# A change to a kernel

A Trainium2 kernel in raw Bass. Each change is traced through the code before it is run; then its result is given, and at the end why.

## The inputs

From the reference program:

~~~python
kernel_name = 'mk_adj_preln_d1_adj_256_a09931'
_drawn_inputs = setup_inputs
def setup_inputs(seed: int = 0):
    np.random.seed(seed)
    _w = jnp.asarray
    def _rec_inputs():
        import jax
        import jax.numpy as jnp
        _gk = jax.random.key(seed)
        x = -0.0006008 + 1.001 * jax.random.normal(jax.random.fold_in(_gk, 1), (8192, 256), jnp.float32)
        _a = jax.random.bernoulli(jax.random.fold_in(_gk, 2), 0.000488281, (8192, 8192))
        adj = _a.astype(jnp.int32)
        return x, adj
    x, adj = _rec_inputs()
    def _L0_gnn_setup():
        import jax, jax.numpy as jnp
        import numpy as np
        N, D_IN, D_OUT = (10000, 256, 256)
        key = jax.random.key(seed)
        k1, k2, k3, k4 = jax.random.split(key, 4)
        def xavier(k, shape, gain=1.414):
            fan_in, fan_out = (shape[0], shape[1])
            bound = gain * np.sqrt(6.0 / (fan_in + fan_out))
            return jax.random.uniform(k, shape, jnp.float32, -bound, bound)
        return {'input': jax.random.normal(k1, (N, D_IN), jnp.float32), 'adj': jax.random.randint(k2, (N, N), 0, 2, jnp.int32), 'M': N, 'W': xavier(k3, (D_IN, D_OUT)), 'b': jnp.zeros((D_OUT,), jnp.float32), 'a': xavier(k4, (D_OUT, 1))}
    _L0_gnn_all = _L0_gnn_setup()
    _L0_gnn_in = {k: v for k, v in _L0_gnn_all.items() if k in ('W', 'b', 'a', )}
    del _L0_gnn_all
    return {
        "x": x,
        "adj": adj,
        "L0_gnn_W": _L0_gnn_in["W"],
        "L0_gnn_b": _L0_gnn_in["b"],
        "L0_gnn_a": _L0_gnn_in["a"],
    }
def setup_inputs(seed=0):
    import zlib
    import numpy as np
    out = dict(_drawn_inputs(seed))
    spreads = {'L0_gnn_b': (0.0, 0.547)}
    factors = {}
    for name, (base, spread) in spreads.items():
        noise = np.random.default_rng([zlib.crc32(name.encode()), seed]).standard_normal(out[name].shape)
        drawn = base * np.exp(spread * noise) if base else spread * noise
        out[name] = jnp.asarray(drawn.astype(out[name].dtype))
    for name, factor in factors.items():
        out[name] = (out[name] * factor).astype(out[name].dtype)
    return out
~~~

## The kernel

This version passes the check below. Parts that the changes do not touch are left out, as marked.

~~~python
import concourse.bass as bass
from concourse import mybir
from contextlib import ExitStack
def gnn_layer(nc: bass.Bass, x: bass.AP, adj: bass.AP, W: bass.AP, b: bass.AP, a: bass.AP, out: bass.AP):
    f32, bf16, i32, u32 = mybir.dt.float32, mybir.dt.bfloat16, mybir.dt.int32, mybir.dt.uint32
    ALU, ACT, AX = mybir.AluOpType, mybir.ActivationFunctionType, mybir.AxisListType
    P = 128
    N, D = x.shape
    T = N // P
    DK = D // P
    HALF = N // 2
    NBLK = 8
    BW = N // NBLK
    BANK = 512
    NB = BW // BANK
    NCH = 4
    CW = BW // NCH
    NF = NCH * 8
    K = 16
    NG = 5
    CAP = NG * P
    LW = K + 2
    TW = D + 2
    ONE, E = D, D + 1
    NEG = -1e30
    EPS = 1e-5
    BATCH = 16
    NBATCH = T // BATCH
    QUAD = 4
    LAG = 2 * NBATCH
    GB = 8
    EXPMASK, MANT, EBIAS = 0x7F800000, 23, 127
    table = nc.dram_tensor("table", (N, TW), f32, kind="Internal").ap()
    erow = nc.dram_tensor("erow", (T, P), f32, kind="Internal").ap()
    x_b = x.rearrange("(n i p) d -> n p i d", p=P, i=BATCH)
# ... lines 36 to 40 left out
    with ExitStack() as ctx:
        def sb(name, shape, dt):
            return ctx.enter_context(nc.sbuf_tensor(name, shape, dt))
        def ps(name, shape, dt=f32):
            return ctx.enter_context(nc.psum_tensor(name, shape, dt))
        def sem(name):
            return ctx.enter_context(nc.semaphore(name))
        ident = sb("ident", [P, P], f32)
# ... lines 49 to 51 left out
        w_sb = sb("w_sb", [P, DK, D], f32)
        bias = sb("bias", [P, D], f32)
        avec = sb("avec", [P, D], f32)
# ... lines 55 to 75 left out
        which = sb("which", [P, 2, NG, K], f32)
# ... lines 77 to 91 left out
        rden = sb("rden", [P, 1], f32)
        xt = sb("xt", [P, 2, D], f32)
        ot = sb("ot", [P, 2, D], f32)
        xb = sb("xb", [P, 2, BATCH * D], f32)
        xrows = xb[:, :, :].rearrange("p b (i d) -> p b i d", d=D)
        stats = sb("stats", [P, BATCH, 6], f32)
        msum = sb("msum", [P, BATCH], f32)
        mdif = sb("mdif", [P, BATCH], f32)
        var = sb("var", [P, BATCH], f32)
        std = sb("std", [P, BATCH], f32)
        rstd = sb("rstd", [P, BATCH], f32)
        nmr = sb("nmr", [P, BATCH], f32)
        h = sb("h", [P, 2, D], f32)
        hT = sb("hT", [P, 2, D], f32)
        zb = sb("zb", [P, 2, D], f32)
        th = sb("th", [P, 2, D], f32)
        junk = sb("junk", [P, D], f32)
        stage = sb("stage", [P, 2, QUAD, TW], f32)
        hsum = sb("hsum", [P, 2, QUAD], f32)
        escore = sb("escore", [P, 2, QUAD], f32)
        epen = sb("epen", [P, 2, QUAD], f32)
        escores = sb("escores", [P, T], f32)
# ... lines 114 to 120 left out
        tiles = sb("tiles", [1, T], i32)
# ... lines 122 to 125 left out
        pT = [ps(f"pT{p}", [P, BANK]) for p in range(2)]
        pz = [ps(f"pz{p}", [P, BANK]) for p in range(2)]
# ... lines 128 to 135 left out
        x_in = [sem(f"x_in{p}") for p in range(2)]
        var_ready = sem("var_ready")
        std_ready = sem("std_ready")
        rstd_ready = sem("rstd_ready")
        h_ready = [sem(f"h_ready{p}") for p in range(2)]
        hT_psum = [sem(f"hT_psum{p}") for p in range(2)]
        hT_ready = [sem(f"hT_ready{p}") for p in range(2)]
        z_psum = [sem(f"z_psum{p}") for p in range(2)]
        z_staged = [sem(f"z_staged{p}") for p in range(2)]
        zb_ready = [sem(f"zb_ready{p}") for p in range(2)]
        th_ready = [sem(f"th_ready{p}") for p in range(2)]
        dotted = [sem(f"dotted{p}") for p in range(2)]
        staged = sem("staged")
        stored = sem("stored")
        stage_free = [sem(f"stage_free{p}") for p in range(2)]
# ... lines 151 to 197 left out
        NL = T // GB
        NQ = T // 4
        NCONST = 10 + NBLK
        block = ctx.enter_context(nc.Block())
        def steps(engine, step, scans):
# ... lines 203 to 219 left out
            step(T // 2 - 1, 1, scanning=False, ahead=0)
        def free(m):
            return m + 1
        def ready(m):
            return m + 2
        def free2(n):
            return n + 1
        def ready2(n):
            return n + 3
        def after(k, par):
            return (k, 1) if par == 0 else (k + 1, 0)
        def before(k, par):
            return (k, 0) if par == 1 else (k - 1, 1)
        @block.sync
        def _(sp):
            sp.dma_start(w_sb[:, :, :], W.rearrange("(k p) d -> p k d", p=P)).then_inc(params_in, 16)
            sp.dma_start(bias[:, :], b.partition_broadcast(P)).then_inc(params_in, 16)
            sp.dma_start(avec[:, :], a.rearrange("d o -> (o d)").partition_broadcast(P)).then_inc(params_in, 16)
            with sp.Fori(0, T // 2) as k:
                for par in range(2):
                    for i in range(2):
                        sp.wait_ge(adj_free[par][i], free(k))
                        sp.dma_start(adj_sb[:, par, i, :],
                                     adj_t[bass.ds(2 * k + par, 1), i, :, :].rearrange("o p c -> (o p) c"))\
                          .then_inc(adj_in[par][i], 16)
            sp.wait_ge(list_ready, 1)
            count = sp.value_load(ntiles[0:1, 0:1], min_val=0, max_val=T)
            with sp.If(count > 0):
                for par in range(2):
                    sp.wait_ge(ot_out[par], 16 * (T // 2))
                sp.wait_ge(et_ready, 1)
                sp.dma_start(erow[:, :], eT[:, :]).then_inc(erow_out, 16)
                sp.wait_ge(erow_out, 16)
                sp.sem_inc(g_stored, 1)
                with sp.Fori(0, count) as r:
                    tile = sp.value_load(tiles[0:1, bass.ds(r, 1)], min_val=0, max_val=T - 1)
                    sp.wait_ge(g_stored, free(r))
                    sp.dma_start(g_mask_i, adj[bass.ds(tile * P, P), :]).then_inc(g_adj, 16)
                    sp.dma_start(g_w_f, erow.rearrange("t p -> (t p)").partition_broadcast(P)).then_inc(g_e, 16)
                    sp.dma_start(xt[:, 0, :], x[bass.ds(tile * P, P), :]).then_inc(g_x, 16)
                    for g in range(NL):
                        if g >= 2:
                            sp.wait_ge(g_mm[1], NQ // 2 * r + g - 1)
                        sp.dma_start(g_tab[g % 2], table_g[g]).then_inc(g_table[g % 2], 16)
                    sp.wait_ge(g_ot, r + 1)
                    sp.dma_start(out[bass.ds(tile * P, P), :], ot[:, 0, :]).then_inc(g_out, 16)
                    sp.wait_ge(g_out, 16 * (r + 1))
                    sp.sem_inc(g_stored, 1)
        @block.gpsimd
        def _(pool):
            for q in range(2):
                pool.sem_inc(stage_free[q], 1)
            nc.gpsimd.memset(ident[:, :], 0.0).then_inc(gconst, 1)
            nc.gpsimd.memset(shifts[:, :, :], 0.0).then_inc(gconst, 1)
            for par in range(2):
                pool.dma_start(xrows[:, par, :, :], x_b[par]).then_inc(x_in[par], 16)
            nc.gpsimd.memset(ones[:, :], 1.0).then_inc(gconst, 1)
            nc.gpsimd.memset(stage[:, :, :, ONE], 1.0).then_inc(consts, 1)
            nc.gpsimd.memset(slots[:, :, :, :], 0.0).then_inc(consts, 1)
            nc.gpsimd.iota(lists[:, :, K + 1], pattern=[[0, T]], base=1, channel_multiplier=1,
# ... lines 280 to 288 left out
            nc.gpsimd.iota(tord[:, :], pattern=[[-1, T]], base=T, channel_multiplier=0,
                           allow_small_or_imprecise_dtypes=True).then_inc(consts, 1)
            pool.wait_ge(gconst, 3)
            nc.gpsimd.affine_select(out=ident[:, :], in_=ident[:, :], compare_op=ALU.not_equal, fill=1.0,
                                    base=0, pattern=[[-1, P]], channel_multiplier=1).then_inc(consts, 1)
# ... lines 294 to 299 left out
            for n in range(NBATCH):
                for q in range(BATCH // QUAD):
                    g = n * (BATCH // QUAD) + q
                    pool.wait_ge(staged, g + 1)
                    pool.dma_start(table_q[g], stage[:, g % 2, :, :]).then_inc(stored, 16)
                    pool.wait_ge(stored, 16 * (g + 1))
                    pool.sem_inc(stage_free[g % 2], 1)
                if n + 2 < NBATCH:
                    for u in range(2):
                        pool.wait_ge(h_ready[u], ready(BATCH // 2 * (n + 1) - 1))
                    pool.dma_start(xrows[:, n % 2, :, :], x_b[n + 2]).then_inc(x_in[n % 2], 16)
            last_row = pool.alloc_register("last_row")
            pool.reg_mov(last_row, N - 1)
            def gather(k, par):
                n = 2 * k + par
                pool.wait_ge(idx_ready, n + 1)
                pool.wait_ge(acc_ready, free2(n))
                pool.sem_inc(gathering, 1)
                for g in range(NG):
                    pool.indirect_dma_start(
                        out=slots[:, par, g, :], out_offset=None, in_=table[:, :],
                        in_offset=bass.IndirectOffsetOnAxis(ap=idx[:, par, g:g + 1], axis=0),
                        bounds_check=last_row, oob_is_err=False).then_inc(gathered[par], 16)
                for g in range(NG):
                    last = nc.gpsimd.tensor_scalar(back[:, par, g, :], number[:, :], owner[:, par, g:g + 1], None,
                                                   op0=ALU.is_equal)
                last.then_inc(back_ready, 1)
            with pool.Fori(0, T // 2) as k:
                gather(k, 0)
                gather(k, 1)
        @block.scalar
        def _(act):
            for par in range(2):
                for i in range(2):
                    act.sem_inc(adj_free[par][i], 1)
            def scan(k, par, halves=(0, 1)):
                for i in halves:
                    act.wait_ge(adj_in[par][i], 16 * (k + 1))
                    act.wait_ge(mask_free[par][i], free(k))
                    nc.scalar.activation(mask[:, par, i, :], adj_sb[:, par, i, :], ACT.Relu,
                                         accum_out=halfdeg[:, i, bass.ds(2 * k + par, 1)])\
                      .then_inc(adj_free[par][i], 1)
            def relu(d, bp, hf, j):
                m, u = 4 * (4 * d + 2 * bp + hf) + j // 2, j % 2
                act.wait_ge(hT_psum[u], free(m))
                i = 8 * hf + j
                nc.scalar.activation(h[:, u, :], xrows[:, bp, bass.ds(i, 1), :].rearrange("p o d -> p (o d)"),
                                     ACT.Relu, scale=rstd[:, bass.ds(i, 1)],
                                     bias=nmr[:, bass.ds(i, 1)]).then_inc(h_ready[u], 1)
            def stage_z(d, bp, hf, j):
                m, u, q = 4 * (4 * d + 2 * bp + hf) + j // 2, j % 2, j // 4
                act.wait_ge(z_psum[u], ready(m))
                if j % 4 == 0:
                    act.wait_ge(stage_free[q], free(4 * d + 2 * bp + hf))
                nc.scalar.copy(stage[:, q, j % 4, 0:D], pz[u][:, 0:D]).then_inc(z_staged[u], 1)
            def tanh(d, bp, hf, j):
                m, u, q = 4 * (4 * d + 2 * bp + hf) + j // 2, j % 2, j // 4
                act.wait_ge(zb_ready[u], ready(m))
                act.wait_ge(dotted[u], free(m))
                nc.scalar.activation(th[:, u, :], zb[:, u, :], ACT.Tanh,
                                     accum_out=hsum[:, q, j % 4:j % 4 + 1]).then_inc(th_ready[u], 1)
            for u in range(2):
                act.sem_inc(h_ready[u], 1)
                act.sem_inc(z_staged[u], 1)
                act.sem_inc(th_ready[u], 1)
            with act.Fori(0, NBATCH // 2) as d:
                for bp in range(2):
                    act.wait_ge(var_ready, 2 * d + bp + 1)
                    nc.scalar.activation(std[:, :], var[:, :], ACT.Sqrt).then_inc(std_ready, 1)
                    act.wait_ge(rstd_ready, 2 * d + bp + 1)
                    with act.Fori(0, 2) as hf:
                        relu(d, bp, hf, 0)
                        relu(d, bp, hf, 1)
                        for j in range(8):
                            stage_z(d, bp, hf, j)
                            if j + 2 < 8:
                                relu(d, bp, hf, j + 2)
                            tanh(d, bp, hf, j)
                    scan(2 * d + bp, 0)
                    scan(2 * d + bp, 1)
            def load_x(k, par):
                act.wait_ge(ot_ready, free2(2 * k + par))
                act.dma_start(xt[:, par, :], x_t[bass.ds(2 * k + par, 1), :, :].rearrange("o p d -> (o p) d"))\
                   .then_inc(xt_in[par], 16)
            def store(k, par):
                act.wait_ge(ot_ready, ready2(2 * k + par))
                act.dma_start(out_t[bass.ds(2 * k + par, 1), :, :].rearrange("o p d -> (o p) d"), ot[:, par, :])\
                   .then_inc(ot_out[par], 16)
            def step(k, par, first=False, scanning=True, ahead=3):
                if scanning:
                    scan(k + LAG // 2 + 1, par, [0])
                act.wait_ge(arg_ready, 2 * k + par + 1)
                nc.scalar.activation(wt[:, par, :], arg[:, :], ACT.Exp).then_inc(wt_ready, 1)
                if scanning:
                    scan(k + LAG // 2 + 1, par, [1])
                if not first:
                    store(*before(k, par))
                load_x(k, par)
# ... lines 398 to 401 left out
            for par in range(2):
                act.wait_ge(ot_out[par], 16 * (T // 2))
            act.wait_ge(list_ready, 1)
            count = act.value_load(ntiles[0:1, 0:1], min_val=0, max_val=T)
            with act.If(count > 0):
                with act.Fori(0, count) as r:
                    act.wait_ge(g_nmax, r + 1)
                    nc.scalar.activation(g_w_f, g_w_f, ACT.Exp, bias=nmax[:, :],
                                         accum_out=den[:, :]).then_inc(g_w, 1)
        @block.tensor
        def _(pe):
# ... lines 413 to 419 left out
            pe.wait_ge(params_in, 48)
            def pack(k, par, halves=(0, 1)):
                for i in halves:
                    pe.wait_ge(adj_free[par][i], ready(k))
                    if i == 0:
                        pe.wait_ge(packed_free[par], free(k))
                    for j in range(NBLK // 2):
                        for n in range(NB):
                            last = nc.tensor.matmul(packed[par][n][:, :], shifts[:, i * NBLK // 2 + j, :],
                                                    mask[:, par, i, j * BW + n * BANK:j * BW + (n + 1) * BANK],
                                                    start=(i == 0 and j == 0), stop=(i == 1 and j == NBLK // 2 - 1))
                    last.then_inc(mask_free[par][i], 1)
            def turn(d, bp, hf, j):
                m, u = 4 * (4 * d + 2 * bp + hf) + j // 2, j % 2
                pe.wait_ge(h_ready[u], ready(m))
                pe.wait_ge(hT_ready[u], free(m))
                for c in range(DK):
                    last = nc.tensor.transpose(pT[u][:, c * P:(c + 1) * P], h[:, u, c * P:(c + 1) * P], ident[:, :])
                last.then_inc(hT_psum[u], 1)
            def project(d, bp, hf, j):
                m, u = 4 * (4 * d + 2 * bp + hf) + j // 2, j % 2
                pe.wait_ge(hT_ready[u], ready(m))
                pe.wait_ge(z_staged[u], free(m))
                for c in range(DK):
                    last = nc.tensor.matmul(pz[u][:, 0:D], hT[:, u, c * P:(c + 1) * P], w_sb[:, c, :],
                                            start=(c == 0), stop=(c == DK - 1))
                last.then_inc(z_psum[u], 1)
            with pe.Fori(0, NBATCH // 2) as d:
                for bp in range(2):
                    with pe.Fori(0, 2) as hf:
                        turn(d, bp, hf, 0)
                        for j in range(8):
                            if j + 1 < 8:
                                turn(d, bp, hf, j + 1)
                            project(d, bp, hf, j)
                    pack(2 * d + bp, 0)
                    pack(2 * d + bp, 1)
            for u in range(2):
                pe.wait_ge(z_staged[u], ready(T // 2 - 1))
            def prefix(n):
                nc.tensor.matmul(end, upto[:, :], found[:, bass.ds(n, 1)], start=True, stop=True).then_inc(end_ready, 1)
            def look_up(k, par, ahead=True):
                n = 2 * k + par
                pe.wait_ge(band_ready, n + 1)
                if ahead:
                    prefix(n + 1)
                for g in range(NG):
                    last = nc.tensor.matmul(found_at[:, g, :], band[:, par, g * P:(g + 1) * P],
                                            lists[:, bass.ds(n, 1), :].rearrange("p o w -> p (o w)"),
                                            start=True, stop=True)
                last.then_inc(found_at_ready, 1)
            def scores_back(k, par):
                n = 2 * k + par
                pe.wait_ge(back_ready, n + 1)
                pe.wait_ge(which_e_ready, n + 1)
                for g in range(NG):
                    last = nc.tensor.matmul(es, back[:, par, g, :], which_e[:, par, g, :],
                                            start=(g == 0), stop=(g == NG - 1))
                last.then_inc(es_ready, 1)
            def max_out(k, par):
                pe.wait_ge(nmax_ready, 2 * k + par + 1)
                for g in range(NG):
                    last = nc.tensor.matmul(nmax_at[:, g:g + 1], band[:, par, g * P:(g + 1) * P], nmax[:, :],
                                            start=True, stop=True)
                last.then_inc(nmax_at_ready, 1)
            def sum_edges(k, par):
                n = 2 * k + par
                pe.wait_ge(wback_ready, n + 1)
                pe.wait_ge(ot_ready, free2(n))
                for g in range(NG):
                    last = nc.tensor.matmul(acc[par][:, 0:D + 1], wback[:, par, g, :], slots[:, par, g, 0:D + 1],
                                            start=(g == 0), stop=(g == NG - 1))
                last.then_inc(acc_ready, 1)
            def step(k, par, first=False, scanning=True, ahead=3):
                scores_back(k, par)
                max_out(k, par)
                if scanning:
                    pack(*after(k + LAG // 2, par))
                sum_edges(k, par)
                if ahead >= 2:
                    look_up(k + 1, par, ahead=(ahead == 3))
            pack(LAG // 2, 0)
            prefix(0)
            for par in range(2):
# ... lines 504 to 510 left out
            with pe.If(count > 0):
                nc.tensor.transpose(pz[0][0:T, 0:P], escores[:, :], ident[:, :]).then_inc(et_psum, 1)
                with pe.Fori(0, count) as r:
                    def products(q):
# ... lines 515 to 517 left out
                        for c in range(4):
                            last = nc.tensor.matmul(acc[0][:, 0:D], g_wTs[q % 2][:, c * P:(c + 1) * P],
                                                    g_tab[g % 2][:, 4 * (q % 2) + c, 0:D],
                                                    start=(q == 0 and c == 0), stop=(q == NQ - 1 and c == 3))
                        last.then_inc(g_mm[q % 2], 1)
                        return last
                    pe.wait_ge(g_w, r + 1)
                    for q in range(NQ):
                        if q >= 2:
                            pe.wait_ge(g_wT[q % 2], NQ // 2 * r + q // 2)
                        for c in range(4):
                            last = nc.tensor.transpose(packed[q % 2][0][:, c * P:(c + 1) * P],
                                                       g_w_f[:, (4 * q + c) * P:(4 * q + c + 1) * P], ident[:, :])
                        last.then_inc(g_tr[q % 2], 1)
                        if q >= 1:
                            products(q - 1)
                    products(NQ - 1)
        @block.vector
        def _(dve):
# ... lines 537 to 545 left out
            def find(k, par):
                dve.wait_ge(mask_free[par][1], ready(k))
                v.tensor_tensor(deg[:, bass.ds(2 * k + par, 1)], halfdeg[:, 0, bass.ds(2 * k + par, 1)],
                                halfdeg[:, 1, bass.ds(2 * k + par, 1)], op=ALU.add)
                chunks = [packed[par][c * CW // BANK][:, c * CW % BANK:c * CW % BANK + CW] for c in range(NCH)]
                for c in range(NCH):
                    v.max(out=vals[:, 0, 8 * c:8 * c + 8], in_=chunks[c])
                v.drain()
                for c in range(NCH):
                    last = v.max_index(out=pos[:, 8 * c:8 * c + 8], in_max=vals[:, 0, 8 * c:8 * c + 8],
                                       in_values=chunks[c])
                last.then_inc(packed_free[par], 1)
            def collect(k, par):
                v.drain()
                v.tensor_single_scalar(expo[:, 0, :], vals[:, 0, :].bitcast(i32), EXPMASK, op=ALU.bitwise_and)
                v.drain()
                v.tensor_tensor(vals[:, 1, :], vals[:, 0, :], expo[:, 0, :].bitcast(f32), op=ALU.subtract)
                v.tensor_tensor(col[:, :], base[:, :, :].rearrange("p c e -> p (c e)"), pos[:, :], op=ALU.subtract)
                v.drain()
                v.tensor_single_scalar(expo[:, :, :], vals[:, :, :].bitcast(i32), MANT, op=ALU.logical_shift_right)
                v.drain()
                for o in range(2):
                    v.scalar_tensor_tensor(key[:, o, :], in0=expo[:, o, :], scalar=-float(BW), in1=col[:, :],
                                           op0=ALU.mult, op1=ALU.add)
                v.drain()
                v.scalar_tensor_tensor(key2[:, :], in0=vals[:, :, :].rearrange("p o f -> p (o f)"), scalar=0.0,
                                       in1=key[:, :, :].rearrange("p o f -> p (o f)"), op0=ALU.is_gt, op1=ALU.mult)
                v.drain()
                v.max(out=top[:, 0:8], in_=key2[:, :])
                v.drain()
                v.match_replace(out=key2[:, :], in_to_replace=top[:, 0:8], in_values=key2[:, :], imm_value=0.0)
                v.drain()
                v.max(out=top[:, 8:16], in_=key2[:, :])
                v.drain()
                v.tensor_scalar(junk16[:, :], top[:, :], 0.0, None, op0=ALU.is_gt, op1=ALU.add,
                                accum_out=found[:, bass.ds(2 * k + par, 1)])
                v.tensor_scalar(lists[:, bass.ds(2 * k + par, 1), 0:K].rearrange("p o s -> p (o s)"), top[:, :],
                                1.0, None, op0=ALU.mult)
                v.drain()
            def copy_hT(d, bp, hf, j):
                m, u = 4 * (4 * d + 2 * bp + hf) + j // 2, j % 2
                dve.wait_ge(hT_psum[u], ready(m))
                dve.wait_ge(z_psum[u], free(m))
                nc.vector.tensor_copy(hT[:, u, :], pT[u][:, 0:D]).then_inc(hT_ready[u], 1)
            def add_bias(d, bp, hf, j):
                m, u, q = 4 * (4 * d + 2 * bp + hf) + j // 2, j % 2, j // 4
                dve.wait_ge(z_staged[u], ready(m))
                dve.wait_ge(th_ready[u], free(m))
                nc.vector.tensor_tensor(zb[:, u, :], stage[:, q, j % 4, 0:D], bias[:, :],
                                        op=ALU.add).then_inc(zb_ready[u], 1)
            def dot_a(d, bp, hf, j):
                m, u, q = 4 * (4 * d + 2 * bp + hf) + j // 2, j % 2, j // 4
                dve.wait_ge(th_ready[u], ready(m))
                nc.vector.scalar_tensor_tensor(junk[:, :], in0=th[:, u, :], scalar=1.0, in1=avec[:, :],
                                               op0=ALU.mult, op1=ALU.mult,
                                               accum_out=escore[:, q, j % 4:j % 4 + 1]).then_inc(dotted[u], 1)
            def scores(d, bp, hf, q):
                nc.vector.drain()
                nc.vector.tensor_scalar(epen[:, q, :], hsum[:, q, :], 0.0, NEG, op0=ALU.is_equal, op1=ALU.mult)
                nc.vector.drain()
                g = 2 * (4 * d + 2 * bp + hf) + q
                nc.vector.tensor_tensor(escores[:, bass.ds(QUAD * g, QUAD)], escore[:, q, :], epen[:, q, :], op=ALU.add)
                nc.vector.tensor_tensor(stage[:, q, :, E], escore[:, q, :], epen[:, q, :],
                                        op=ALU.add).then_inc(staged, 1)
            with dve.Fori(0, NBATCH // 2) as d:
                for bp in range(2):
                    v = nc.vector
                    with dve.Fori(0, BATCH) as i:
                        dve.wait_ge(x_in[bp], 16 * (d + 1))
                        v.bn_stats(out=stats[:, bass.ds(i, 1), :].rearrange("p o s -> p (o s)"),
                                   in_=xrows[:, bp, bass.ds(i, 1), :].rearrange("p o d -> p (o d)"))
                    v.drain()
                    v.tensor_tensor(msum[:, :], stats[:, :, 1], stats[:, :, 4], op=ALU.add)
                    v.tensor_tensor(mdif[:, :], stats[:, :, 1], stats[:, :, 4], op=ALU.subtract)
                    v.tensor_tensor(var[:, :], stats[:, :, 2], stats[:, :, 5], op=ALU.add)
                    v.drain()
                    v.scalar_tensor_tensor(mdif[:, :], in0=mdif[:, :], scalar=0.25, in1=mdif[:, :],
                                           op0=ALU.mult, op1=ALU.mult)
                    v.tensor_scalar(var[:, :], var[:, :], 1.0 / D, EPS, op0=ALU.mult, op1=ALU.add)
                    v.drain()
                    v.tensor_tensor(var[:, :], var[:, :], mdif[:, :], op=ALU.add).then_inc(var_ready, 1)
                    dve.wait_ge(std_ready, 2 * d + bp + 1)
                    v.reciprocal(rstd[:, :], std[:, :])
                    v.drain()
                    v.scalar_tensor_tensor(nmr[:, :], in0=msum[:, :], scalar=-0.5, in1=rstd[:, :],
                                           op0=ALU.mult, op1=ALU.mult).then_inc(rstd_ready, 1)
                    with dve.Fori(0, 2) as hf:
                        copy_hT(d, bp, hf, 0)
                        copy_hT(d, bp, hf, 1)
                        for j in range(8):
                            add_bias(d, bp, hf, j)
                            if j + 2 < 8:
                                copy_hT(d, bp, hf, j + 2)
                            dot_a(d, bp, hf, j)
                            if j % 4 == 3:
                                scores(d, bp, hf, j // 4)
                    for par in range(2):
                        find(2 * d + bp, par)
                        collect(2 * d + bp, par)
            v = nc.vector
            def select(k, par):
                dve.wait_ge(found_at_ready, 2 * k + par + 1)
                v.tensor_tensor(which[:, par, :, :], nth[:, :, :],
                                found_at[:, :, K:K + 1].broadcast_to([P, NG, K]), op=ALU.is_equal)
                v.tensor_copy(owner[:, par, :], found_at[:, :, K + 1])
                v.drain()
                v.tensor_tensor(edge[:, :, :], which[:, par, :, :], found_at[:, :, 0:K], op=ALU.mult)
                v.drain()
                v.tensor_reduce(ekey[:, :], edge[:, :, :], axis=AX.X, op=ALU.add)
                v.drain()
                v.tensor_scalar(idx[:, par, :], ekey[:, :], -1.0, float(N), op0=ALU.mult, op1=ALU.add)\
                 .then_inc(idx_ready, 1)
# ... lines 658 to 689 left out
            def lay_out(k, par):
                v.scalar_tensor_tensor(band[:, par, :], in0=place[:, :], scalar=ends[:, :], in1=begun[:, :],
                                       op0=ALU.is_lt, op1=ALU.mult).then_inc(band_ready, 1)
# ... lines 693 to 709 left out
            def step(k, par, first=False, scanning=True, ahead=3):
                if ahead >= 1:
                    select(*after(k, par))
                score_edges(k, par)
                if not first:
                    finish(*before(k, par))
                row_max(k, par)
                if ahead >= 2:
                    bounds(k + 1, par)
                    begin(k + 1, par)
                less_max(k, par)
                if ahead >= 2:
                    lay_out(k + 1, par)
                if scanning:
                    find(k + LAG // 2, par)
                weigh(k, par)
                if scanning:
                    collect(k + LAG // 2, par)
# ... lines 728 to 786 left out
_INS = ['x', 'adj', 'L0_gnn_W', 'L0_gnn_b', 'L0_gnn_a']
def kernel(**inputs):
# ... lines 789 to 794 left out
    for name in _INS:
        v = _np.ascontiguousarray(inputs[name])
        arrays[f"in_{name}_dram"] = v
        args.append(nc.dram_tensor(f"in_{name}_dram", v.shape, _mybir.dt.from_np(v.dtype), kind="ExternalInput").ap())
    out = nc.dram_tensor("out_dram", args[0].shape, _mybir.dt.float32, kind="ExternalOutput").ap()
# ... lines 800 to 802 left out
~~~

## The check

Each version is built for the chip and then run in the instruction-level simulator with its race detector on. The run must end, and the outputs must be finite and agree with the reference within bounds. A version can fail by a data race, a semaphore race, a deadlock, NaN or inf, wrong values, a read of memory that it has not written, or a refusal by the build. The simulator fills memory that was never written with NaN and refuses most reads of bytes that still belong to an earlier tile. The race detector takes semaphore waits and drains, with what follows from them, as order. Queue order serves between TensorE's matmuls and transposes, except in the row-tile case below; on another engine it does not order a compute instruction's write after an earlier compute instruction's read, whatever the distance. It also counts as data races, when nothing orders them, two engines on one PSUM bank and 32-partition quadrant, reads included; two matmuls from different row tiles of one tiling mode into one bank and quadrant; and two Pool instructions in which different Q7 cores both read or both write the same 16 partitions, the cores being counted from each operand's start partition. A wait on an engine's compute instruction covers its earlier compute instructions. Most reads of SBUF or PSUM bytes last written under another tensor's name are refused, padding included.

## Change 1, to the kernel above

~~~diff
--- before.py
+++ after.py
@@ -24,10 +24,11 @@
     ONE, E = D, D + 1
     NEG = -1e30
     EPS = 1e-5
-    BATCH = 16
+    BATCH = 8
     NBATCH = T // BATCH
+    NPAIR = BATCH // 2
     QUAD = 4
-    LAG = 2 * NBATCH
+    LAG = NBATCH
     GB = 8
     EXPMASK, MANT, EBIAS = 0x7F800000, 23, 127
     table = nc.dram_tensor("table", (N, TW), f32, kind="Internal").ap()
@@ -92,20 +93,19 @@
         rden = sb("rden", [P, 1], f32)
         xt = sb("xt", [P, 2, D], f32)
         ot = sb("ot", [P, 2, D], f32)
-        xb = sb("xb", [P, 2, BATCH * D], f32)
-        xrows = xb[:, :, :].rearrange("p b (i d) -> p b i d", d=D)
+        xb = sb("xb", [P, 2, GB * TW], f32)
+        xrows = xb[:, :, 0:BATCH * D].rearrange("p b (i d) -> p b i d", d=D)
         stats = sb("stats", [P, BATCH, 6], f32)
         msum = sb("msum", [P, BATCH], f32)
         mdif = sb("mdif", [P, BATCH], f32)
         var = sb("var", [P, BATCH], f32)
         std = sb("std", [P, BATCH], f32)
-        rstd = sb("rstd", [P, BATCH], f32)
-        nmr = sb("nmr", [P, BATCH], f32)
-        h = sb("h", [P, 2, D], f32)
-        hT = sb("hT", [P, 2, D], f32)
-        zb = sb("zb", [P, 2, D], f32)
-        th = sb("th", [P, 2, D], f32)
-        junk = sb("junk", [P, D], f32)
+        rstd = sb("rstd", [P, 2, BATCH], f32)
+        nmr = sb("nmr", [P, 2, BATCH], f32)
+        h = sb("h", [P, 2, 2, D], f32)
+        hT = sb("hT", [P, 2, 2 * D], f32)
+        zb = sb("zb", [P, 2, 2, D], f32)
+        th = sb("th", [P, 2, 2, D], f32)
         stage = sb("stage", [P, 2, QUAD, TW], f32)
         hsum = sb("hsum", [P, 2, QUAD], f32)
         escore = sb("escore", [P, 2, QUAD], f32)
@@ -228,6 +228,15 @@
             return n + 3
         def after(k, par):
             return (k, 1) if par == 0 else (k + 1, 0)
+        def use(d, bp, j):
+            return NPAIR // 2 * (2 * d + bp) + j // 2, j % 2
+        def next_batch(d, bp):
+            return (d, 1) if bp == 0 else (d + 1, 0)
+        def pair(d, bp, j):
+            if j >= NPAIR:
+                d, bp = next_batch(d, bp)
+                j -= NPAIR
+            return None if isinstance(d, int) and d == NBATCH // 2 else (d, bp, j)
         def before(k, par):
             return (k, 0) if par == 1 else (k - 1, 1)
         @block.sync
@@ -271,8 +280,6 @@
                 pool.sem_inc(stage_free[q], 1)
             nc.gpsimd.memset(ident[:, :], 0.0).then_inc(gconst, 1)
             nc.gpsimd.memset(shifts[:, :, :], 0.0).then_inc(gconst, 1)
-            for par in range(2):
-                pool.dma_start(xrows[:, par, :, :], x_b[par]).then_inc(x_in[par], 16)
             nc.gpsimd.memset(ones[:, :], 1.0).then_inc(gconst, 1)
             nc.gpsimd.memset(stage[:, :, :, ONE], 1.0).then_inc(consts, 1)
             nc.gpsimd.memset(slots[:, :, :, :], 0.0).then_inc(consts, 1)
@@ -304,10 +311,6 @@
                     pool.dma_start(table_q[g], stage[:, g % 2, :, :]).then_inc(stored, 16)
                     pool.wait_ge(stored, 16 * (g + 1))
                     pool.sem_inc(stage_free[g % 2], 1)
-                if n + 2 < NBATCH:
-                    for u in range(2):
-                        pool.wait_ge(h_ready[u], ready(BATCH // 2 * (n + 1) - 1))
-                    pool.dma_start(xrows[:, n % 2, :, :], x_b[n + 2]).then_inc(x_in[n % 2], 16)
             last_row = pool.alloc_register("last_row")
             pool.reg_mov(last_row, N - 1)
             def gather(k, par):
@@ -330,6 +333,8 @@
         @block.scalar
         def _(act):
             for par in range(2):
+                act.dma_start(xrows[:, par, :, :], x_b[par]).then_inc(x_in[par], 16)
+            for par in range(2):
                 for i in range(2):
                     act.sem_inc(adj_free[par][i], 1)
             def scan(k, par, halves=(0, 1)):
@@ -339,44 +344,67 @@
                     nc.scalar.activation(mask[:, par, i, :], adj_sb[:, par, i, :], ACT.Relu,
                                          accum_out=halfdeg[:, i, bass.ds(2 * k + par, 1)])\
                       .then_inc(adj_free[par][i], 1)
-            def relu(d, bp, hf, j):
-                m, u = 4 * (4 * d + 2 * bp + hf) + j // 2, j % 2
+            def relu(d, bp, j):
+                m, u = use(d, bp, j)
                 act.wait_ge(hT_psum[u], free(m))
-                i = 8 * hf + j
-                nc.scalar.activation(h[:, u, :], xrows[:, bp, bass.ds(i, 1), :].rearrange("p o d -> p (o d)"),
-                                     ACT.Relu, scale=rstd[:, bass.ds(i, 1)],
-                                     bias=nmr[:, bass.ds(i, 1)]).then_inc(h_ready[u], 1)
-            def stage_z(d, bp, hf, j):
-                m, u, q = 4 * (4 * d + 2 * bp + hf) + j // 2, j % 2, j // 4
+                for i in range(2):
+                    t = 2 * j + i
+                    last = nc.scalar.activation(h[:, u, i, :], xrows[:, bp, t, :], ACT.Relu,
+                                                scale=rstd[:, bp, t:t + 1], bias=nmr[:, bp, t:t + 1])
+                last.then_inc(h_ready[u], 1)
+            def load_batch(d, bp):
+                for u in range(2):
+                    act.wait_ge(h_ready[u], ready(use(d, bp, NPAIR - 2)[0]))
+                act.dma_start(xrows[:, bp, :, :], x_b[bass.ds(2 * d + 2 + bp, 1)].rearrange("o p i d -> (o p) i d"))\
+                   .then_inc(x_in[bp], 16)
+            def stage_z(d, bp, j):
+                m, u = use(d, bp, j)
+                q, i = j // 2, 2 * (j % 2)
                 act.wait_ge(z_psum[u], ready(m))
-                if j % 4 == 0:
-                    act.wait_ge(stage_free[q], free(4 * d + 2 * bp + hf))
-                nc.scalar.copy(stage[:, q, j % 4, 0:D], pz[u][:, 0:D]).then_inc(z_staged[u], 1)
-            def tanh(d, bp, hf, j):
-                m, u, q = 4 * (4 * d + 2 * bp + hf) + j // 2, j % 2, j // 4
+                if i == 0:
+                    act.wait_ge(stage_free[q], free(2 * d + bp))
+                nc.scalar.copy(stage[:, q, i:i + 2, 0:D], pz[u].rearrange("p (i d) -> p i d", d=D))\
+                  .then_inc(z_staged[u], 1)
+            def tanh(d, bp, j):
+                m, u = use(d, bp, j)
                 act.wait_ge(zb_ready[u], ready(m))
                 act.wait_ge(dotted[u], free(m))
-                nc.scalar.activation(th[:, u, :], zb[:, u, :], ACT.Tanh,
-                                     accum_out=hsum[:, q, j % 4:j % 4 + 1]).then_inc(th_ready[u], 1)
+                for i in range(2):
+                    t = 2 * (j % 2) + i
+                    last = nc.scalar.activation(th[:, u, i, :], zb[:, u, i, :], ACT.Tanh,
+                                                accum_out=hsum[:, j // 2, t:t + 1])
+                last.then_inc(th_ready[u], 1)
+            def root(d, bp):
+                act.wait_ge(var_ready, 2 * d + bp + 1)
+                nc.scalar.activation(std[:, :], var[:, :], ACT.Sqrt).then_inc(std_ready, 1)
+            def project(d):
+                for bp in range(2):
+                    for j in range(NPAIR):
+                        stage_z(d, bp, j)
+                        ahead = pair(d, bp, j + 2)
+                        if ahead:
+                            if ahead[2] == 0:
+                                act.wait_ge(rstd_ready, 2 * ahead[0] + ahead[1] + 1)
+                            relu(*ahead)
+                        tanh(d, bp, j)
+                        if j == 1:
+                            if not isinstance(d, int):
+                                load_batch(d, bp)
+                            if ahead and pair(d, bp, NPAIR):
+                                root(*next_batch(d, bp))
+                        if j < 2:
+                            scan(d, bp, [j])
             for u in range(2):
                 act.sem_inc(h_ready[u], 1)
                 act.sem_inc(z_staged[u], 1)
                 act.sem_inc(th_ready[u], 1)
-            with act.Fori(0, NBATCH // 2) as d:
-                for bp in range(2):
-                    act.wait_ge(var_ready, 2 * d + bp + 1)
-                    nc.scalar.activation(std[:, :], var[:, :], ACT.Sqrt).then_inc(std_ready, 1)
-                    act.wait_ge(rstd_ready, 2 * d + bp + 1)
-                    with act.Fori(0, 2) as hf:
-                        relu(d, bp, hf, 0)
-                        relu(d, bp, hf, 1)
-                        for j in range(8):
-                            stage_z(d, bp, hf, j)
-                            if j + 2 < 8:
-                                relu(d, bp, hf, j + 2)
-                            tanh(d, bp, hf, j)
-                    scan(2 * d + bp, 0)
-                    scan(2 * d + bp, 1)
+            root(0, 0)
+            act.wait_ge(rstd_ready, 1)
+            relu(0, 0, 0)
+            relu(0, 0, 1)
+            with act.Fori(0, NBATCH // 2 - 1) as d:
+                project(d)
+            project(NBATCH // 2 - 1)
             def load_x(k, par):
                 act.wait_ge(ot_ready, free2(2 * k + par))
                 act.dma_start(xt[:, par, :], x_t[bass.ds(2 * k + par, 1), :, :].rearrange("o p d -> (o p) d"))\
@@ -429,33 +457,42 @@
                                                     mask[:, par, i, j * BW + n * BANK:j * BW + (n + 1) * BANK],
                                                     start=(i == 0 and j == 0), stop=(i == 1 and j == NBLK // 2 - 1))
                     last.then_inc(mask_free[par][i], 1)
-            def turn(d, bp, hf, j):
-                m, u = 4 * (4 * d + 2 * bp + hf) + j // 2, j % 2
+            def turn(d, bp, j):
+                m, u = use(d, bp, j)
                 pe.wait_ge(h_ready[u], ready(m))
                 pe.wait_ge(hT_ready[u], free(m))
-                for c in range(DK):
-                    last = nc.tensor.transpose(pT[u][:, c * P:(c + 1) * P], h[:, u, c * P:(c + 1) * P], ident[:, :])
+                for i in range(2):
+                    for c in range(DK):
+                        last = nc.tensor.transpose(pT[u][:, i * D + c * P:i * D + (c + 1) * P],
+                                                   h[:, u, i, c * P:(c + 1) * P], ident[:, :])
                 last.then_inc(hT_psum[u], 1)
-            def project(d, bp, hf, j):
-                m, u = 4 * (4 * d + 2 * bp + hf) + j // 2, j % 2
+            def multiply(d, bp, j):
+                m, u = use(d, bp, j)
                 pe.wait_ge(hT_ready[u], ready(m))
                 pe.wait_ge(z_staged[u], free(m))
-                for c in range(DK):
-                    last = nc.tensor.matmul(pz[u][:, 0:D], hT[:, u, c * P:(c + 1) * P], w_sb[:, c, :],
-                                            start=(c == 0), stop=(c == DK - 1))
+                for i in range(2):
+                    for c in range(DK):
+                        last = nc.tensor.matmul(pz[u][:, i * D:(i + 1) * D],
+                                                hT[:, u, i * D + c * P:i * D + (c + 1) * P], w_sb[:, c, :],
+                                                start=(c == 0), stop=(c == DK - 1))
                 last.then_inc(z_psum[u], 1)
-            with pe.Fori(0, NBATCH // 2) as d:
+            def project(d):
                 for bp in range(2):
-                    with pe.Fori(0, 2) as hf:
-                        turn(d, bp, hf, 0)
-                        for j in range(8):
-                            if j + 1 < 8:
-                                turn(d, bp, hf, j + 1)
-                            project(d, bp, hf, j)
-                    pack(2 * d + bp, 0)
-                    pack(2 * d + bp, 1)
+                    for j in range(NPAIR):
+                        if pair(d, bp, j + 1):
+                            multiply(*pair(d, bp, j + 1))
+                        if pair(d, bp, j + 2):
+                            turn(*pair(d, bp, j + 2))
+                        if 1 <= j < 3:
+                            pack(d, bp, [j - 1])
+            turn(0, 0, 0)
+            multiply(0, 0, 0)
+            turn(0, 0, 1)
+            with pe.Fori(0, NBATCH // 2 - 1) as d:
+                project(d)
+            project(NBATCH // 2 - 1)
             for u in range(2):
-                pe.wait_ge(z_staged[u], ready(T // 2 - 1))
+                pe.wait_ge(z_staged[u], ready(T // 4 - 1))
             def prefix(n):
                 nc.tensor.matmul(end, upto[:, :], found[:, bass.ds(n, 1)], start=True, stop=True).then_inc(end_ready, 1)
             def look_up(k, par, ahead=True):
@@ -493,11 +530,11 @@
             def step(k, par, first=False, scanning=True, ahead=3):
                 scores_back(k, par)
                 max_out(k, par)
+                if ahead >= 2:
+                    look_up(k + 1, par, ahead=(ahead == 3))
                 if scanning:
                     pack(*after(k + LAG // 2, par))
                 sum_edges(k, par)
-                if ahead >= 2:
-                    look_up(k + 1, par, ahead=(ahead == 3))
             pack(LAG // 2, 0)
             prefix(0)
             for par in range(2):
@@ -582,67 +619,82 @@
                 v.tensor_scalar(lists[:, bass.ds(2 * k + par, 1), 0:K].rearrange("p o s -> p (o s)"), top[:, :],
                                 1.0, None, op0=ALU.mult)
                 v.drain()
-            def copy_hT(d, bp, hf, j):
-                m, u = 4 * (4 * d + 2 * bp + hf) + j // 2, j % 2
+            def statistics(d, bp, tiles):
+                for i in tiles:
+                    if i == 0:
+                        dve.wait_ge(x_in[bp], 16 * (d + 1))
+                    v.bn_stats(out=stats[:, i, :], in_=xrows[:, bp, i, :])
+            def variance():
+                v.drain()
+                v.tensor_tensor(msum[:, :], stats[:, :, 1], stats[:, :, 4], op=ALU.add)
+                v.tensor_tensor(mdif[:, :], stats[:, :, 1], stats[:, :, 4], op=ALU.subtract)
+                v.tensor_tensor(var[:, :], stats[:, :, 2], stats[:, :, 5], op=ALU.add)
+                v.drain()
+                v.scalar_tensor_tensor(mdif[:, :], in0=mdif[:, :], scalar=0.25, in1=mdif[:, :],
+                                       op0=ALU.mult, op1=ALU.mult)
+                v.tensor_scalar(var[:, :], var[:, :], 1.0 / D, EPS, op0=ALU.mult, op1=ALU.add)
+                v.drain()
+                v.tensor_tensor(var[:, :], var[:, :], mdif[:, :], op=ALU.add).then_inc(var_ready, 1)
+            def normaliser(d, bp):
+                dve.wait_ge(std_ready, 2 * d + bp + 1)
+                v.reciprocal(rstd[:, bp, :], std[:, :])
+                v.drain()
+                v.scalar_tensor_tensor(nmr[:, bp, :], in0=msum[:, :], scalar=-0.5, in1=rstd[:, bp, :],
+                                       op0=ALU.mult, op1=ALU.mult).then_inc(rstd_ready, 1)
+            def copy_hT(d, bp, j):
+                m, u = use(d, bp, j)
                 dve.wait_ge(hT_psum[u], ready(m))
                 dve.wait_ge(z_psum[u], free(m))
-                nc.vector.tensor_copy(hT[:, u, :], pT[u][:, 0:D]).then_inc(hT_ready[u], 1)
-            def add_bias(d, bp, hf, j):
-                m, u, q = 4 * (4 * d + 2 * bp + hf) + j // 2, j % 2, j // 4
+                v.tensor_copy(hT[:, u, :], pT[u][:, :]).then_inc(hT_ready[u], 1)
+            def add_bias(d, bp, j):
+                m, u = use(d, bp, j)
+                q, i = j // 2, 2 * (j % 2)
                 dve.wait_ge(z_staged[u], ready(m))
                 dve.wait_ge(th_ready[u], free(m))
-                nc.vector.tensor_tensor(zb[:, u, :], stage[:, q, j % 4, 0:D], bias[:, :],
-                                        op=ALU.add).then_inc(zb_ready[u], 1)
-            def dot_a(d, bp, hf, j):
-                m, u, q = 4 * (4 * d + 2 * bp + hf) + j // 2, j % 2, j // 4
+                v.tensor_tensor(zb[:, u, :, :], stage[:, q, i:i + 2, 0:D],
+                                bias[:, :].unsqueeze(1).broadcast_to([P, 2, D]), op=ALU.add)\
+                 .then_inc(zb_ready[u], 1)
+            def dot_a(d, bp, j):
+                m, u = use(d, bp, j)
                 dve.wait_ge(th_ready[u], ready(m))
-                nc.vector.scalar_tensor_tensor(junk[:, :], in0=th[:, u, :], scalar=1.0, in1=avec[:, :],
-                                               op0=ALU.mult, op1=ALU.mult,
-                                               accum_out=escore[:, q, j % 4:j % 4 + 1]).then_inc(dotted[u], 1)
-            def scores(d, bp, hf, q):
-                nc.vector.drain()
-                nc.vector.tensor_scalar(epen[:, q, :], hsum[:, q, :], 0.0, NEG, op0=ALU.is_equal, op1=ALU.mult)
-                nc.vector.drain()
-                g = 2 * (4 * d + 2 * bp + hf) + q
-                nc.vector.tensor_tensor(escores[:, bass.ds(QUAD * g, QUAD)], escore[:, q, :], epen[:, q, :], op=ALU.add)
-                nc.vector.tensor_tensor(stage[:, q, :, E], escore[:, q, :], epen[:, q, :],
-                                        op=ALU.add).then_inc(staged, 1)
-            with dve.Fori(0, NBATCH // 2) as d:
+                for i in range(2):
+                    t = 2 * (j % 2) + i
+                    last = v.scalar_tensor_tensor(th[:, u, i, :], in0=th[:, u, i, :], scalar=1.0, in1=avec[:, :],
+                                                  op0=ALU.mult, op1=ALU.mult,
+                                                  accum_out=escore[:, j // 2, t:t + 1])
+                last.then_inc(dotted[u], 1)
+            def scores(d, bp, q):
+                g = 2 * (2 * d + bp) + q
+                v.drain()
+                v.tensor_scalar(epen[:, q, :], hsum[:, q, :], 0.0, NEG, op0=ALU.is_equal, op1=ALU.mult)
+                v.drain()
+                v.tensor_tensor(escores[:, bass.ds(QUAD * g, QUAD)], escore[:, q, :], epen[:, q, :], op=ALU.add)
+                v.tensor_tensor(stage[:, q, :, E], escore[:, q, :], epen[:, q, :], op=ALU.add).then_inc(staged, 1)
+            def project(d):
                 for bp in range(2):
-                    v = nc.vector
-                    with dve.Fori(0, BATCH) as i:
-                        dve.wait_ge(x_in[bp], 16 * (d + 1))
-                        v.bn_stats(out=stats[:, bass.ds(i, 1), :].rearrange("p o s -> p (o s)"),
-                                   in_=xrows[:, bp, bass.ds(i, 1), :].rearrange("p o d -> p (o d)"))
-                    v.drain()
-                    v.tensor_tensor(msum[:, :], stats[:, :, 1], stats[:, :, 4], op=ALU.add)
-                    v.tensor_tensor(mdif[:, :], stats[:, :, 1], stats[:, :, 4], op=ALU.subtract)
-                    v.tensor_tensor(var[:, :], stats[:, :, 2], stats[:, :, 5], op=ALU.add)
-                    v.drain()
-                    v.scalar_tensor_tensor(mdif[:, :], in0=mdif[:, :], scalar=0.25, in1=mdif[:, :],
-                                           op0=ALU.mult, op1=ALU.mult)
-                    v.tensor_scalar(var[:, :], var[:, :], 1.0 / D, EPS, op0=ALU.mult, op1=ALU.add)
-                    v.drain()
-                    v.tensor_tensor(var[:, :], var[:, :], mdif[:, :], op=ALU.add).then_inc(var_ready, 1)
-                    dve.wait_ge(std_ready, 2 * d + bp + 1)
-                    v.reciprocal(rstd[:, :], std[:, :])
-                    v.drain()
-                    v.scalar_tensor_tensor(nmr[:, :], in0=msum[:, :], scalar=-0.5, in1=rstd[:, :],
-                                           op0=ALU.mult, op1=ALU.mult).then_inc(rstd_ready, 1)
-                    with dve.Fori(0, 2) as hf:
-                        copy_hT(d, bp, hf, 0)
-                        copy_hT(d, bp, hf, 1)
-                        for j in range(8):
-                            add_bias(d, bp, hf, j)
-                            if j + 2 < 8:
-                                copy_hT(d, bp, hf, j + 2)
-                            dot_a(d, bp, hf, j)
-                            if j % 4 == 3:
-                                scores(d, bp, hf, j // 4)
-                    for par in range(2):
-                        find(2 * d + bp, par)
-                        collect(2 * d + bp, par)
-            v = nc.vector
+                    for j in range(NPAIR):
+                        if pair(d, bp, j + 1):
+                            copy_hT(*pair(d, bp, j + 1))
+                        add_bias(d, bp, j)
+                        if pair(d, bp, NPAIR):
+                            if j < 2:
+                                statistics(*next_batch(d, bp), range(4 * j, 4 * j + 4))
+                            if j == 1:
+                                variance()
+                            if j == 2:
+                                normaliser(*next_batch(d, bp))
+                        dot_a(d, bp, j)
+                        if j % 2 == 1:
+                            scores(d, bp, j // 2)
+                    find(d, bp)
+                    collect(d, bp)
+            statistics(0, 0, range(BATCH))
+            variance()
+            normaliser(0, 0)
+            copy_hT(0, 0, 0)
+            with dve.Fori(0, NBATCH // 2 - 1) as d:
+                project(d)
+            project(NBATCH // 2 - 1)
             def select(k, par):
                 dve.wait_ge(found_at_ready, 2 * k + par + 1)
                 v.tensor_tensor(which[:, par, :, :], nth[:, :, :],
~~~

### Trace

1. Hunks in order.
 - Constants: BATCH 16→8, so NBATCH = 8; NPAIR = 4; LAG = NBATCH = 8 (before, 2·4 = 8).
 - Buffers: `xb` 4096→2064 floats per slot; `rstd`, `nmr` doubled by batch parity; `h`, `hT`, `zb`, `th` hold two row tiles per slot; `junk` removed.
 - Helpers `use`, `next_batch`, `pair`.
 - Pool: both `xrows` loads removed, with their `h_ready` waits.
 - ACT: takes the loads; `relu`, `stage_z`, `tanh` by pairs; `root`; rotated `project`; `scan` one half at a time.
 - PE: `turn`, `multiply` on full banks of `pT`, `pz`; `pack` one half at a time; the later `step` issues `look_up` before `pack` and `sum_edges`.
 - DVE: statistics of the next batch inside the current one; `dot_a` writes `th` in place; two `v = nc.vector` lines go.

2. Counts. `use` gives m = 2(2d+bp) + j//2, u = j%2. First batch: m = 0,0,1,1. Batch (1,1): m = 6,6,7,7. Batch (3,1): 14,14,15,15. Each u has 16 uses = T/4, and with the initial increment `z_staged` ends at 17 = `ready(T // 4 - 1)`. Stage group g = 2(2d+bp)+q runs 0..15, matching Pool's 8·2 loop and `stored` up to 256. Scans `scan(d, bp, [j])` cover k = 0..3, par 0,1: eight tiles = LAG, so the later `pack(LAG // 2, 0)` still starts at tile 8. Counts close.

3. Loads. `x_b` now has 8 entries. The first two go out at the top of ACT; loop d = 0..2 loads 2d+2+bp = 2..7; the peeled d = 3 loads nothing because `if not isinstance(d, int)`. DVE waits `x_in[bp]` ≥ 16(d+1), at most 64 = four loads.
 Is overwriting `xrows[:, bp]` ordered after its readers? At j = 1 `relu(*ahead)` for pair 3 has been issued, and `load_batch` waits `h_ready[u]` ≥ `ready(2(2d+bp)+1)` for both u: all four pairs complete. DVE's `bn_stats` readers precede `rstd_ready`, which ACT awaited before that batch's first `relu`. Closed. Each semaphore has one load in flight at a time, since the preceding one was consumed along that same chain.

4. Small statistics buffers, DVE queue order not serving for a write after a read. `stats` is read in `variance`, which drains afterwards before the next `bn_stats`. `msum` is read by `nmr` and rewritten after the next `variance`'s opening `v.drain()`. `var` is rewritten after DVE waited `std_ready` of the previous root. `std` is rewritten by `root` after `var_ready`, an increment later than the previous `reciprocal`. `rstd[:, bp]` for batch n+1 overwrites batch n−1's: `normaliser` waits on `root(n+1)`'s increment, issued on ACT after every relu of n−1. Closed.

5. Deadlock over the rotated loops, batch 0.
 - Prologue: DVE statistics → var → ACT sqrt → normaliser → relu 0,1 → PE turn 0 → DVE copy 0 → PE multiply 0, turn 1.
 - j = 0: DVE copy 1 (turn 1 done); ACT stage_z 0; DVE add_bias 0, four statistics from `x_in[1]`; ACT relu 2, tanh 0, scan half 0; DVE dot 0. PE multiply 1, turn 2.
 - j = 1: ACT stage_z 1, relu 3, tanh 1, load, then `root` waits `var_ready`. DVE needs copy 2 (turn 2, from relu 2), add_bias 1 and statistics before `variance`; none lies behind `root`. PE's pack half 0 needs the scan already done.
 - j = 2: ACT stage_z 2, then waits `rstd_ready`. DVE's copy 3 and add_bias 2 need only PE turn 3 and stage_z 2, so `normaliser` is reached; then relu of the next pair 0, tanh 2. PE multiply 3, turn next 0, pack half 1 (scanned at ACT j = 1).
 - j = 3: PE multiply next 0 needs DVE copy next 0, which needs that turn. No cycle.
 Middle, d = 1, bp = 1: next is (2,0), `x_in[0]` ≥ 48, loaded in (1,0). Last, (3,1): `pair` gives None for j ≥ 4, on all three engines alike; `root` and statistics are skipped together. `find(d, bp)` waits `mask_free[bp][1]` from pack half 1. It ends.

6. PSUM. `turn` fills columns 0..511 of `pT[u]`, one bank, after `hT_ready[u]` ≥ m+1; the copy out waits `hT_psum`. `multiply` runs two groups in `pz[u]`, one finished before the next starts; the Trainium skill's PSUM page says `first_mm` clears bits and not data, so the second `start` leaves the first 256 columns' sums intact. `stage_z` reads after `z_psum`; PE returns after `z_staged`. Slices `i * D + c * P` match between pT, hT and the row tile.

7. SBUF reuse. Does in-place `th` race? `tanh` waits `dotted[u]` ≥ m+1, `dot_a` waits `th_ready`; the increment is on the last of the two instructions and covers the first. `hsum[:, q]` is rewritten only after `zb_ready` of the next batch, a DVE increment later than `scores(q)`. `escore` and `epen` have drains in the other `scores` or in `find`. `zb` waits `th_ready`, and `stage` waits `stage_free`. `hT` waits `z_psum`. All ordered.
 `staged` covers ACT's copies because DVE awaited `z_staged` for both pairs. The tile order, 4q + 2(j%2) + i, agrees in stage, hsum and escore.

8. `look_up(k + 1, par)` moved. It waits `band_ready`, from `lay_out(k + 1, par)`, which DVE issues before `find` and `weigh`; printed DVE order has no need of the moved `pack` or `sum_edges` there, since `find(k + LAG // 2, par)` takes an earlier pack. `band_ready` also orders DVE's previous `select` read of `found_at`. `found` columns and `lists` columns 0:K were collected steps earlier.
 What did the old place cover? `select` used to see `sum_edges` of the same PE step finished. Now it may overlap. `owner` and `which_e` readers are still covered through `scores_back`, ahead of `look_up`; `wback`'s earlier reader is in the preceding PE step. The bank question, `found_at` against `acc[par]`, depends on the left-out PSUM views; `score_edges`, `bounds`, `begin`, `less_max` and `weigh` are also left out. Nothing printed puts those two in one bank.

9. Build. SBUF falls: −16256 B for xb, +8192 for h/hT/zb/th, −1024 for junk. Operands: ScalarE and VectorE read fp32 PSUM, 512 elements in one bank; bias broadcast has step 0 on a free dim. Within the printed part `v` is bound only by the two removed lines, and the function's opening lines are left out, so its definition cannot be read. `pz[u].rearrange` is called on the tensor rather than a slice, a form not otherwise printed for PSUM.

10. Weighing: no race, cycle or wrong index follows from printed lines. The riskiest new access is the ACT load over `xrows[:, bp]`, closed by `act.wait_ge(h_ready[u], ready(use(d, bp, NPAIR - 2)[0]))` together with the `rstd_ready` wait. The remaining doubts are the hidden bank of `found_at` and the two builder spellings. A pass is the forecast.

Verdict before the run: it passes the check (chance of passing: 76 in 100).

### Result

The version passed the check.

## Why change 1 passed

A near version failed with a data race:

~~~text
RaceCondition: Single-core race (core 0)
WRITE(junk) without proper synchronization with prior op WRITE(junk) which is DVE instruction #24, but this WRITE is only synchronized with DVE instructions through #19.
Prior Instruction I-2099 : DVE TensorScalarPtr wait:S[th_ready0]>=R[DVE_tmp_2079] out=[dt.float32@junk_set:[[256, 128], [1, 256]], dt.float32@escore_set:[[8, 128], [1, 1]]] in=[dt.float32@th_set:[[1024, 128], [1, 256]], 1, dt.float32@avec_set:[[256, 128], [1, 256]]] op0=AluOpType.mult reverse0=False op1=AluOpType.mult reverse1=False apply_transpose=False is_tensor_scalar_addr=False is_scalar_tensor_tensor=True is_tensor_tensor_scan=False negate_second_output=False 
[cut]
~~~

From that version to this one:

~~~diff
--- before.py
+++ after.py
@@ -107,5 +107,4 @@
         zb = sb("zb", [P, 2, 2, D], f32)
         th = sb("th", [P, 2, 2, D], f32)
-        junk = sb("junk", [P, D], f32)
         stage = sb("stage", [P, 2, QUAD, TW], f32)
         hsum = sb("hsum", [P, 2, QUAD], f32)
@@ -282,6 +281,4 @@
             nc.gpsimd.memset(ident[:, :], 0.0).then_inc(gconst, 1)
             nc.gpsimd.memset(shifts[:, :, :], 0.0).then_inc(gconst, 1)
-            for par in range(2):
-                pool.dma_start(xrows[:, par, :, :], x_b[par]).then_inc(x_in[par], 16)
             nc.gpsimd.memset(ones[:, :], 1.0).then_inc(gconst, 1)
             nc.gpsimd.memset(stage[:, :, :, ONE], 1.0).then_inc(consts, 1)
@@ -336,4 +333,6 @@
         @block.scalar
         def _(act):
+            for par in range(2):
+                act.dma_start(xrows[:, par, :, :], x_b[par]).then_inc(x_in[par], 16)
             for par in range(2):
                 for i in range(2):
@@ -494,5 +493,5 @@
             project(NBATCH // 2 - 1)
             for u in range(2):
-                pe.wait_ge(z_staged[u], ready(T // 2 - 1))
+                pe.wait_ge(z_staged[u], ready(T // 4 - 1))
             def prefix(n):
                 nc.tensor.matmul(end, upto[:, :], found[:, bass.ds(n, 1)], start=True, stop=True).then_inc(end_ready, 1)
@@ -661,5 +660,5 @@
                 for i in range(2):
                     t = 2 * (j % 2) + i
-                    last = v.scalar_tensor_tensor(junk[:, :], in0=th[:, u, i, :], scalar=1.0, in1=avec[:, :],
+                    last = v.scalar_tensor_tensor(th[:, u, i, :], in0=th[:, u, i, :], scalar=1.0, in1=avec[:, :],
                                                   op0=ALU.mult, op1=ALU.mult,
                                                   accum_out=escore[:, j // 2, t:t + 1])
@@ -667,4 +666,5 @@
             def scores(d, bp, q):
                 g = 2 * (2 * d + bp) + q
+                v.drain()
                 v.tensor_scalar(epen[:, q, :], hsum[:, q, :], 0.0, NEG, op0=ALU.is_equal, op1=ALU.mult)
                 v.drain()
~~~

The easiest place to break is `dot_a`. Change 1 makes it issue two `scalar_tensor_tensor` instructions per pair, with no wait or drain between them.

What keeps it right is `v.scalar_tensor_tensor(th[:, u, i, :], in0=th[:, u, i, :], ...`. The full-size result goes over its own input, so i = 0 and i = 1 write disjoint 256-element halves. Their `accum_out` columns differ too. Across uses, `act.wait_ge(dotted[u], free(m))` and `dve.wait_ge(th_ready[u], ready(m))` order the reuse of `th`.

The near version sent both results to `junk[:, :]`. Its message reports WRITE(junk) after WRITE(junk): the prior I-2099 is DVE instruction #24, and the later write is synchronized only through #19. The later instruction is not printed, but the numbers fix it. With I-2099 waiting on `th_ready0` as the i = 0 write of pair 0, `add_bias` is five DVE instructions earlier, #19, with four `bn_stats` between. `th_ready` covers DVE only through that `add_bias`, and any later call's wait covers more, so the later write is i = 1 of the same call.

The deciding rule comes from the check and the message: waits and drains make order, and VectorE queue order does not cover two writes of the same bytes.

The kernel before the change also wrote `junk` repeatedly, but one instruction per tile. There, `add_bias` for the next tile followed the earlier dot product; its `zb_ready` led to tanh, and the next `dot_a` waited on `th_ready`, which covered the earlier write.

The trace in hindsight. The forecast was right. Step 7 decided it: it asks whether in-place `th` races and closes that with the `dotted` and `th_ready` waits. It reaches the right lines but never asks whether the two adjacent DVE instructions write the same bytes, which is the hazard the near version hit; the disjoint halves go unstated.

Recounts agree: 16 uses per u, `z_staged` at 17, `stored` at 256, 16256 B saved in `xb`.

Step 8 rested on left-out lines for the bank of `found_at` against `acc[par]` and for the readers and writers inside `weigh` and `score_edges`. Step 9 left the binding of `v` and `pz[u].rearrange` open. The pass settles these for the build and simulator; no chip run is shown.

To carry over. When a change splits one VectorE instruction into several in a row, check whether their discarded full-size outputs share a scratch buffer, and whether the wait that ordered its reuse still falls between those writes.
